# A change to a kernel

A Trainium2 kernel in raw Bass. Each change is traced through the code before it is run; then its result is given, and at the end why.

## The inputs

From the reference program:

~~~python
kernel_name = 'mk_seq_postln_d2_jaxref_r4_633cd6'
~~~

The reference program's inputs, by name, type and shape:

~~~text
L0_attn_x: float32 [4, 1024, 256]
L0_attn_A: float32 [16]
L0_attn_W_b: float32 [16, 256]
L0_attn_b_b: float32 [16]
L0_attn_W_c: float32 [256, 16]
L0_attn_b_c: float32 [256]
L0_attn_D: float32 [256]
L0_attn_W_t: float32 [1, 256]
L0_attn_b_t: float32 [1]
L0_attn_W_o: float32 [256, 256]
L0_attn_b_o: float32 [256]
L0_ffn_Wg: float32 [256, 8]
L0_ffn_W1: float32 [8, 256, 512]
L0_ffn_b1: float32 [8, 512]
L0_ffn_W2: float32 [8, 512, 256]
L0_ffn_b2: float32 [8, 256]
L1_attn_ln_w: float32 [256]
L1_attn_ln_b: float32 [256]
L1_attn_W_qkv: float32 [256, 768]
L1_attn_b_qkv: float32 [768]
L1_attn_W_proj: float32 [256, 256]
L1_attn_b_proj: float32 [256]
L1_ffn_w_gate: float32 [704, 256]
L1_ffn_w_up: float32 [704, 256]
L1_ffn_w_down: float32 [256, 704]
~~~

## The kernel

This version passes the check below. Parts that the changes do not touch are left out, as marked.

~~~python
from contextlib import ExitStack
import numpy as np
import concourse.bass as bass
from concourse import mybir
F32 = mybir.dt.float32
F32R = mybir.dt.float32r
U32 = mybir.dt.uint32
ALU = mybir.AluOpType
ACT = mybir.ActivationFunctionType
AX = mybir.AxisListType
P = 128
B, S, D = 4, 1024, 256
N = 16
TT = S // P
DC = D // P
HALF = 512
NH = S // HALF
E, HID = 8, 512
HC = HID // P
HEADS, DH = 16, 16
NP = HEADS // 2
NB = 4
CH = P // DH
KT = S // P
STACK = 3 * DH
MROWS = STACK + 2
ROW = 64
LEAD = 12
I = 704
IH = I // 2
BLK = 16
IC = (I + P - 1) // P
WP = 88
WT = I // WP
LN_EPS = 1e-5
STEP = float(2 ** 22 + 16)
BIG = 3.0e38
ST = 256
SA = ST // P
TILES = 2 * B * S // ST + E - 1
T2 = 2 * TT
NG = B * TT // T2
DW = D + E
COLS = TILES * SA
I32 = mybir.dt.int32
class Flow:
    def __init__(self, sem, per):
        self.sem, self.per, self.seen = sem, per, 0
    def inc(self, ins, times=1, by=1):
        ins.then_inc(self.sem, by)
        self.seen += times * by
    def wait(self, eng, b, n):
        eng.wait_ge(self.sem, b * self.per + n)
class Count:
    def __init__(self, sem):
        self.sem, self.seen = sem, 0
    def inc(self, ins, by=1):
        ins.then_inc(self.sem, by)
        self.seen += by
    def wait(self, eng, n):
        eng.wait_ge(self.sem, n)
def transformer(nc, xT, state_cols, WtT, WbT, Wc4, WoT, Dv, bo, sel, Wg, W1, b1, W2, b2, rev,
                lnw_d, lnb_d, Wqkv, bqkv_d, Wproj, bproj, w_gate, w_up, w_down, ident_d, out):
    ctx = ExitStack()
    with ctx:
        def sb(name, shape, dt=F32):
            return ctx.enter_context(nc.sbuf_tensor(name, shape, dt))
        def sem(name):
            return ctx.enter_context(nc.semaphore(name))
        ident = sb("ident", [P, P])
# ... lines 71 to 78 left out
        wqkv = sb("wqkv", [P, DC, 3 * D])
# ... lines 80 to 85 left out
        X = sb("X", [P, TT, D])
        XT = sb("XT", [P, DC, S])
        st = sb("st", [P, TT, 6])
        mv = sb("mv", [P, TT, 2])
        ve = sb("ve", [P, 2, TT])
# ... lines 91 to 114 left out
        which = sb("which", [P, B, 2, TT])
# ... lines 116 to 118 left out
        lane = sb("lane", [P, P])
        token = sb("token", [P, B * TT])
        lowi = sb("lowi", [P, B, 2, TT], U32)
        low = sb("low", [P, B, 2, TT])
# ... lines 123 to 137 left out
        V = sb("V", [P, KT, HEADS, 32])
        Pb = sb("Pb", [P, 2, 4, HALF])
        OT = sb("OT", [P, 4, S])
        MX = sb("MX", [P, 2, 2, TT, 2])
        NM = sb("NM", [P, 2, TT])
        NMs = sb("NMs", [P, 2, 2, TT], F32R)
        MR = sb("MR", [4 * TT, 2, P], F32R)
        ones = sb("ones", [2, S])
        rc = sb("rc", [P, 2, HEADS])
        R = OT[:, 0:2, :].rearrange("p g s -> p (g s)").rearrange("p (t d) -> p t d", t=TT)
# ... lines 148 to 168 left out
        lowhot = [entry(v, P) for v in (OTf[:, 0:2 * S], OTf[:, 2 * S:], Vf[:, 0:2 * S], Vf[:, 2 * S:])]
        highhot = [entry(v[:, 0:2 * TT * COLS], COLS) for v in (
            Khf, XT[:, :, :].rearrange("p c s -> p (c s)"), X[:, :, :].rearrange("p t d -> p (t d)"), Qhf)]
        GT = XT[:, 0, 0:HALF].rearrange("p (c o n) -> p c o n", c=DC, o=DC)
# ... lines 173 to 176 left out
        OP = OTf.rearrange("p (u n) -> p u n", u=NP)
        Ql = [OT[:, 3, :], Ql1[:, :]]
        Kl = [OT[:, 2, :], Kl1[:, :]]
        ZN = OTf[:, 2 * S:4 * S].rearrange("p (t d) -> p t d", t=TT)
        ON = [Pb[:, k, 0, 0:D] for k in range(2)]
        MT = XT
        XQ = Pf[0]
        XW = Pf[1][:, TT * D // 2:]
        SGb, Hb, qn_h, qm_h, HQ = (OTf[:, k * I:(k + 1) * I] for k in range(5))
        HT = Pf[1][:, 0:IC * P].rearrange("p (c n) -> p c n", c=IC)
# ... lines 187 to 189 left out
        PS = ctx.enter_context(nc.psum_tensor("PS", [P, 8, HALF], F32))
        def h_dram(name, shape):
            return nc.dram_tensor(name, shape, F32, kind="Internal").ap()
        x_mid = h_dram("x_mid", [B * S, D])
        y_slot = h_dram("y_slot", [TILES * ST, D])
        s_const = sem("s_const")
        s_pro = sem("s_pro")
        s_proA = sem("s_proA")
        s_scan = sem("s_scan")
        s_proT = sem("s_proT")
        s_wq = sem("s_wq")
        s_wld = sem("s_wld")
        s_late = sem("s_late")
        s_wqn = sem("s_wqn")
        s_wtr = sem("s_wtr")
        s_wev = sem("s_wev")
        s_one = sem("s_one")
        UN = 2 * TT * 2
        SLOTS = NP * UN + NP
        STK = 16 * 12
        flows = dict(
            **{f"gat{g}": 16 * 4 for g in range(4)}, xin=16, cp=1, svc=1, y1=TT, y2=TT,
            ve=3, rs=6, nm=3, zn=TT, xn=TT * 2, xd=TT, vm=1, trp=4 + 4, xt=4 + 4,
            qkp=8, qka=8, qkv=8, vp=TT, vv=TT, **{f"stk{k}": NP // NB * STK for k in range(NB)}, mrow=16 * 4 * NP,
            slp=SLOTS, sld=SLOTS, nms=NP,
            bp=2 * KT * NP, ex=2 * KT * NP, pv=KT * NP, ov=NP,
            op=TT // 2, on=TT, mp=TT, mt=TT, pr=TT, rr=TT,
            xq=2, gup=TT, sg=TT, hh=TT, hq=TT, htp=TT, htv=TT, dp=TT, dr=TT,
            outd=16, xfree=1, qsf=1, chain=0,
        )
        F = {k: Flow(sem("f_" + k), v) for k, v in flows.items()}
        CHAIN = 136
        F["chain"].per = CHAIN
        C = {k: Count(sem("c_" + k)) for k in (
            "l0", "ve", "rs", "nm", "xn", "lc", "rd", "df", "ee", "mk", "rk", "ah", "ix", "py", "mid0", "mid1",
            "tab", "b1", "w1a", "w1b", "w2a", "w2b", "xa", "xb", "xc", "b2a", "b2b", "wgs", "wgc", "gt", "gte", "gw", "hm", "ht", "hte", "hw",
            "tp", "te", "hp", "hr", "yp", "ye", "sta", "stb")}
        spare = {k: sem("s_held_" + k) for k in ("sp", "pool", "act", "dve", "pe")}
        def hold(eng, name):
            eng.sem_inc(spare[name], 1)
        def tile_of(n):
            return n // 2 + TT // 2 * (n % 2)
        def unit_slot(n):
            return n + max(0, n - 4) // UN
        def turn_slot(p):
            return UN * (p + 1) + 4 + p if p + 1 < NP else SLOTS - 1
        def slot_bank(i):
            return (4, 5, 6, 0, 1, 2)[i % 6] if i < UN else 4 + (i - UN) % 3
        def slot_free(i):
            before = [k for k in range(max(0, i - 8), i) if slot_bank(k) == slot_bank(i)]
            return before[-1] + 1 if before else 0
        block = ctx.enter_context(nc.Block())
        wt_sb = Vf[:, 0:64].rearrange("p (c n) -> p c n", c=DC)
# ... lines 243 to 248 left out
        WN = [Khf[0:WP, :].rearrange("p (t k) -> p t k", t=WT),
# ... lines 250 to 261 left out
        N_CONST, N_LATE = 16 * 10, 16 * 8
        N_TURNS = (4, 8, len(turns))
        w_tile = [12 + n for n in range(4)] + [22 + n for n in range(4)] + [32 + n for n in range(6)]
        @block.sync
        def _(sp):
            def load(dst, src, done=s_const):
                sp.dma_start(dst, src).then_inc(done, 16)
            load(wt_sb, WtT.rearrange("(c p) n -> p c n", p=P))
            load(wb_sb, WbT.rearrange("(c p) n -> p c n", p=P))
# ... lines 271 to 275 left out
            load(sel_sb[:, :], sel)
            load(ident[:, :], ident_d)
            load(wg_sb[:, :, :], Wg.rearrange("(c p) n -> p c n", p=P))
            for b in range(B):
                sp.dma_start(xTb[b], xT.rearrange("(c p) s -> p c s", p=P)[:, :, b * S:(b + 1) * S]).then_inc(s_wq, 16)
            load(b1_sb[:, :], b1, s_late)
            load(rev_sb[:, :, :], rev.rearrange("p (t e) -> p t e", t=TT), s_late)
            load(lnw[:, :], lnw_d, s_late)
            load(lnb[:, :], lnb_d, s_late)
            load(wqkv[:, :, :], Wqkv.rearrange("(c p) n -> p c n", p=P), s_late)
            load(bqkv[:, :], bqkv_d, s_late)
            load(wproj[:, :, :], Wproj.rearrange("(c p) n -> p c n", p=P), s_late)
            load(bproj_sb[:, :], bproj, s_late)
            def load_ffn(w, src):
                sp.dma_start(WN[w], src.rearrange("(t p) k -> p t k", p=WP if w < 2 else P)).then_inc(s_wld, 16)
            for b in range(B):
                C["xn"].wait(sp, TT * (b + 1))
                C[f"mid{b % 2}"].inc(sp.dma_start(x_mid[b * S:(b + 1) * S, :].rearrange("(t p) d -> p t d", p=P), Xa[b % 2]), by=16)
            C["tab"].wait(sp, 1)
            def load_w1(k):
                e = sp.value_load(tab[0:1, k:k + 1], min_val=0, max_val=E - 1)
                if k >= 2:
                    C["hp"].wait(sp, HC * (k - 1))
                C["w1a" if k % 2 == 0 else "w1b"].inc(sp.dma_start(
                    W1t[k % 2], W1[bass.ds(e, 1), :, :].rearrange("o (c p) n -> p (o c) n", p=P)), by=16)
                return e
            def load_w2(k, e):
                if k >= 2:
                    C["yp"].wait(sp, SA * (k - 1))
                if k == 0:
                    C["ix"].wait(sp, 2)
                C["w2a" if k % 2 == 0 else "w2b"].inc(sp.dma_start(
                    W2t[k % 2], W2[bass.ds(e, 1), :, :].rearrange("o (c p) n -> p (o c) n", p=P)), by=16)
                if k >= 2:
                    C["ye"].wait(sp, k - 1)
                C["b2a" if k % 2 == 0 else "b2b"].inc(sp.dma_start(
                    b2t[k % 2], b2[bass.ds(e, 1), :].to_broadcast([P, D])), by=16)
            def store_y(k):
                C["ye"].wait(sp, k + 1)
                C["sta" if k % 2 == 0 else "stb"].inc(sp.dma_start(
                    y_slot[k * ST:(k + 1) * ST, :].rearrange("(a p) d -> p a d", p=P), Ym[k % 2]), by=16)
            e_now = load_w1(0)
            for k in range(TILES):
                if k + 1 < TILES:
                    e_next = load_w1(k + 1)
                load_w2(k, e_now)
                e_now = e_next
                if k == 0:
                    for q in range(2):
                        C[f"mid{q}"].wait(sp, 16 * B // 2)
                    for w, src in enumerate((w_gate, w_up, w_down)):
                        load_ffn(w, src)
                if k >= 2:
                    store_y(k - 2)
            store_y(TILES - 2)
            store_y(TILES - 1)
            sp.wait_ge(s_wev, len(turns))
            sp.wait_ge(s_one, 1)
            for k in range(NB):
                for a in range(2):
                    sp.dma_start(Ks[ROW * a + STACK:ROW * a + MROWS, k, :].bitcast(F32), ones[:, :]).then_inc(s_one, 16)
            with sp.Fori(0, B) as b:
                for p in range(NP):
# ... lines 339 to 343 left out
                    for a in range(2):
# ... lines 345 to 347 left out
                        ql, kl = Ql[c][r:r + DH, :].bitcast(F32), Kl[c][r:r + DH, :].bitcast(F32)
                        for row, (qp, kp) in enumerate(((qh, kh), (ql, kh), (qh, kl))):
                            for dst, src in ((Qs, qp), (Ks, kp)):
                                at = ROW * a + row * DH
                                F[f"stk{k}"].inc(sp.dma_start(dst[at:at + DH, k, :].bitcast(F32), src), by=16)
                F["xn"].wait(sp, b, 2 * TT)
                F["xd"].wait(sp, b, TT)
                hold(sp, "sp")
                F["outd"].inc(sp.dma_start(out.rearrange("(n p) d -> p n d", p=P)[:, bass.ds(b * TT, TT), :],
                                           X[:, :, :]), by=16)
                F["outd"].wait(sp, b, 16)
                sp.sem_inc(F["xfree"].sem, 1)
                F["xfree"].seen += 1
            sp.wait_ge(F["outd"].sem, 16 * B)
        @block.gpsimd
        def _(pool):
            pool.memset(ones[:, :], 1.0).then_inc(s_one, 1)
            for q in range(2):
                C[f"mid{q}"].wait(pool, 16 * B // 2)
            C["ix"].wait(pool, 2)
            for k in range(TILES):
                if k >= 3:
                    C["tp"].wait(pool, k - 2)
                for a in range(SA):
                    C[("xa", "xb", "xc")[k % 3]].inc(pool.indirect_dma_start(
                        Xm[k % 3][:, a, :], None, x_mid[:, :], bass.IndirectOffsetOnAxis(idx[:, SA * k + a:SA * k + a + 1], 0)), by=16)
            C["sta"].wait(pool, 16 * ((TILES + 1) // 2))
            C["stb"].wait(pool, 16 * (TILES // 2))
            C["py"].wait(pool, 1)
            with pool.Fori(0, B) as b:
                F["qsf"].wait(pool, b, 1)
                hold(pool, "pool")
                F["xin"].inc(pool.dma_start(
                    Xin, x_mid.rearrange("(n p) d -> p n d", p=P)[:, bass.ds(b * TT, TT), :]), by=16)
                F["cp"].inc(pool.tensor_copy(posb[:, :, :], posy[:, bass.ds(b, 1), :, :].rearrange("p o k t -> p (o k) t")))
                F["cp"].wait(pool, b, 1)
                hold(pool, "pool")
                for t in range(TT):
                    for k, dst in enumerate((Y1, Y2)):
                        F[f"gat{t // 2}"].inc(pool.indirect_dma_start(
                            dst[:, t, :], None, y_slot[:, :], bass.IndirectOffsetOnAxis(posb[:, k, t:t + 1], 0)), by=16)
                F["y2"].wait(pool, b, TT)
                F["zn"].wait(pool, b, 1)
                hold(pool, "pool")
                F["vm"].inc(pool.memset(V[:, :, :, DH:32], 1.0))
                for p in range(NP):
                    F["sld"].wait(pool, b, turn_slot(p) + 1)
                    if p >= NB:
                        F["bp"].wait(pool, b, 2 * KT * (p - NB + 1))
                    hold(pool, "pool")
                    for a in range(2):
                        for hl in range(2):
                            r, at = ROW * a + STACK + hl, (2 * a + hl) * TT
                            F["mrow"].inc(pool.dma_start(
                                Qs[r:r + 1, p % NB, :].rearrange("o (t q) -> o t q", t=TT).bitcast(F32),
                                MR[at:at + TT, p % 2, :].bitcast(F32)), by=16)
            pool.wait_ge(s_one, 1 + 16 * 2 * NB)
        @block.scalar
        def _(act):
# ... lines 407 to 426 left out
            def normalise(h):
                b, q = h // 2, h // 2 % 2
                C["ve"].wait(act, h + 1)
                C["rs"].inc(act.activation(lnv[:, 0, 0:4], ve[:, 0, 0:4], ACT.Ln))
                C["rs"].wait(act, 2 * h + 1)
                C["rs"].inc(act.activation(y0[:, 0, 0:4], lnv[:, 0, 0:4], ACT.Exp, scale=-0.5))
                C["nm"].wait(act, h + 1)
                if b >= 2 and h % 2 == 0:
                    C[f"mid{q}"].wait(act, 16 * (b // 2))
# ... lines 436 to 439 left out
            for h in range(2 * B):
                normalise(h)
                if h in (4, 7):
                    C["df"].wait(act, 1 + h // 7)
                    C["ee"].inc(act.activation(r1[:, 5, :], r1[:, 4, :], ACT.Exp))
            act.wait_ge(s_late, N_LATE)
            def x_turned(k):
                C["tp"].wait(act, k + 1)
                if k >= 2:
                    C["hp"].wait(act, HC * (k - 1))
                C["te"].inc(act.activation(XTm[k % 2], PS[:, 0, :].rearrange("p (c n) -> p c n", c=DC), ACT.Copy))
# ... lines 451 to 466 left out
            def evac_o(p):
                F["pv"].wait(act, b, KT * (p + 1))
                F["ov"].inc(act.activation(OP[:, p, :], PS[:, 7, :], ACT.Copy))
            with act.Fori(0, B) as b:
                def ln_root(i, w):
                    F["ve"].wait(act, b, i + 1)
                    F["rs"].inc(act.activation(lnv[:, 0:w, :], ve[:, 0:w, :], ACT.Ln))
                    F["rs"].wait(act, b, 2 * i + 1)
                    F["rs"].inc(act.activation(y0[:, 0:w, :], lnv[:, 0:w, :], ACT.Exp, scale=-0.5))
                    F["nm"].wait(act, b, i + 1)
                def scaled(dst, src, w, t):
                    return act.activation(dst[:, t, :], src[:, t, :], ACT.Identity, scale=rstd[:, w, t:t + 1],
                                          bias=nmr[:, w, t:t + 1])
                def turned(base, scale=None):
                    for u in range(4):
                        c, th = u // 2, u % 2
                        F["trp"].wait(act, b, base + u + 1)
                        dst = XT[:, c, th * HALF:(th + 1) * HALF]
                        if scale is None:
                            ins = act.activation(dst, PS[:, u, :], ACT.Copy)
                        else:
                            ins = act.activation(dst, PS[:, u, :], ACT.Identity, scale=lnw[:, c:c + 1],
                                                 bias=lnb[:, c:c + 1])
                        F["xt"].inc(ins)
# ... lines 491 to 530 left out
                def turned_half(th):
                    for c in range(DC):
                        F["trp"].wait(act, b, 4 + 2 * th + c + 1)
                        F["xt"].inc(act.activation(XT[:, c, th * HALF:(th + 1) * HALF], PS[:, 4 * th + c, :], ACT.Copy))
                turned_half(0)
                act.preload_act_table_set("silu_and_others")
                def silu(t):
                    F["gup"].wait(act, b, t + 1)
                    if t:
                        F["hh"].wait(act, b, t)
                    F["sg"].inc(act.activation(SGb.rearrange("p (a n) -> p a n", a=2), PS[:, 0:2, 0:IH], ACT.Silu))
# ... lines 542 to 557 left out
        def _(pe):
# ... lines 559 to 598 left out
            def state_out(h):
                b = h // 2
                if h >= 2:
                    C["lc"].wait(pe, h - 1)
                for q in range(4):
                    if h >= 2:
                        C["xn"].wait(pe, 4 * (h - 2) + q + 1)
                    t = 4 * (h % 2) + q
                    o = PS[:, t, 0:DW]
                    for c in range(DC):
                        pe.matmul(o, xTb[b][:, c, t * P:(t + 1) * P], Gm[:, c, :], start=(c == 0), stop=False)
                    C["l0"].inc(pe.matmul(o, hh_sb[:, t * P:(t + 1) * P], Hz[:, b, :], start=False, stop=True))
            def ranks(g):
                h = 4 + 2 * g
                C["mk"].wait(pe, g + 1)
                C["xn"].wait(pe, 4 * h + 2)
                C["lc"].wait(pe, h + 1)
                m2 = M2[:, :, :].rearrange("p e t -> p (e t)")
                pe.matmul(PS[:, 0, DW:DW + E * T2], below[:, :], m2, start=True, stop=True)
                C["rk"].inc(pe.matmul(PS[:, 1, DW:DW + E * T2], ones_sq[:, :], m2, start=True, stop=True))
            for h in range(2 * B):
                if h == 6:
                    ranks(0)
                    C["rd"].wait(pe, 1)
                state_out(h)
            ranks(1)
            for b in range(B):
                C["ah"].wait(pe, b + 1)
                for n in range(2 * TT):
                    ins = pe.matmul(PS[:, 3, 0:COLS], lowhot[b][:, n, :], highhot[b][:, n, :],
                                    start=(b == 0 and n == 0), stop=(b == B - 1 and n == 2 * TT - 1))
            C["ix"].inc(ins)
            pe.wait_ge(s_late, N_LATE)
            def x_turn(k):
                pe.wait_ge(C[("xa", "xb", "xc")[k % 3]].sem, 16 * SA * (k // 3 + 1))
                if k:
                    C["te"].wait(pe, k)
                for c in range(DC):
                    for a in range(SA):
                        ins = pe.transpose(PS[:, 0, c * ST + a * P:c * ST + (a + 1) * P], Xm[k % 3][:, a, c * P:(c + 1) * P], ident[:, :])
                C["tp"].inc(ins)
            def first_layer(k):
                C["te"].wait(pe, k + 1)
                pe.wait_ge(C["w1a" if k % 2 == 0 else "w1b"].sem, 16 * (k // 2 + 1))
                for hc in range(HC):
                    if k >= 2:
                        C["hr"].wait(pe, HC * (k - 2) + hc // 2 * 2 + 2)
                    for c in range(DC):
                        ins = pe.matmul(PS[:, 2 + 2 * (k % 2) + hc // 2, hc % 2 * ST:(hc % 2 + 1) * ST],
                                        W1t[k % 2][:, c, hc * P:(hc + 1) * P], XTm[k % 2][:, c, :],
                                        start=(c == 0), stop=(c == DC - 1))
                    C["hp"].inc(ins)
            def second_layer(k):
                C["hr"].wait(pe, HC * (k + 1))
                pe.wait_ge(C["w2a" if k % 2 == 0 else "w2b"].sem, 16 * (k // 2 + 1))
                if k >= 2:
                    C["ye"].wait(pe, k - 1)
                for a in range(SA):
                    for hc in range(HC):
                        ins = pe.matmul(PS[:, 6 + k % 2, a * D:(a + 1) * D], HTm[k % 2][:, hc, a * P:(a + 1) * P],
                                        W2t[k % 2][:, hc, :], start=(hc == 0), stop=(hc == HC - 1))
                    C["yp"].inc(ins)
# ... lines 661 to 677 left out
            with pe.Fori(0, B) as b:
                def turn(src, base, wait):
                    for u in range(4):
                        c, th = u // 2, u % 2
                        for q in range(4):
                            t = 4 * th + q
                            if c == 0 and wait is not None:
                                F["zn"].wait(pe, b, wait + t + 1)
                            ins = pe.transpose(PS[:, u, q * P:(q + 1) * P], src[:, t, c * P:(c + 1) * P], ident[:, :])
                        F["trp"].inc(ins)
# ... lines 688 to 697 left out
                def values(t):
                    if t >= 2:
                        F["vv"].wait(pe, b, t - 1)
                    for kc in range(DC):
                        ins = pe.matmul(PS[:, 3 + 4 * (t % 2), 0:D], XT[:, kc, t * P:(t + 1) * P], wqkv[:, kc, 2 * D:3 * D],
                                        start=(kc == 0), stop=(kc == DC - 1))
                    F["vp"].inc(ins)
                def score_max(n):
                    p, r = n // UN, n % UN
                    t, kh, a = r // 4, r % 4 // 2, r % 2
                    if r == 0:
                        F[f"stk{p % NB}"].wait(pe, b, (p // NB + 1) * STK)
                    i = unit_slot(n)
                    if slot_free(i):
                        F["sld"].wait(pe, b, slot_free(i))
                    rows = slice(ROW * a, ROW * a + STACK)
                    F["slp"].inc(pe.matmul(PS[:, slot_bank(i), :], Qs[rows, p % NB, t * P:(t + 1) * P],
                                           Ks[rows, p % NB, kh * HALF:(kh + 1) * HALF], start=True, stop=True))
                def turn_max(p):
                    i = turn_slot(p)
                    F["nms"].wait(pe, b, p + 1)
                    F["sld"].wait(pe, b, slot_free(i))
                    F["slp"].inc(pe.transpose(PS[0:4 * TT, slot_bank(i), 0:P],
                                              NMs[:, :, :, :].rearrange("p a k t -> p (a k t)").bitcast(F32), ident[:, :]))
                issued = [0]
                def maxima(upto):
                    while issued[0] < min(upto, NP * UN):
                        n = issued[0]
                        if n >= UN + 4 and n % UN == 4:
                            turn_max(n // UN - 1)
                        score_max(n)
                        issued[0] += 1
                        if issued[0] == NP * UN:
                            turn_max(NP - 1)
                def transposed_scores(p, kt, qh):
                    n = 2 * (KT * p + kt) + qh
                    if n >= 2:
                        F["ex"].wait(pe, b, n - 1)
                    for a in range(2):
                        rows = slice(ROW * a, ROW * a + MROWS)
                        ins = pe.matmul(PS[:, 2 * qh + a, :], Ks[rows, p % NB, kt * P:(kt + 1) * P],
                                        Qs[rows, p % NB, qh * HALF:(qh + 1) * HALF], start=True, stop=True)
                    F["bp"].inc(ins)
                def weigh(m):
                    p, kt = m // KT, m % KT
                    if kt == 0 and p:
                        F["ov"].wait(pe, b, p)
                    F["ex"].wait(pe, b, 2 * m + 2)
                    for qh in range(2):
                        for a in range(2):
                            j = 2 * a + qh
                            ins = pe.matmul(PS[32 * j:32 * j + 32, 7, :], V[:, kt, 2 * p + a, :], Pb[:, kt % 2, 2 * qh + a, :],
                                            start=(kt == 0), stop=(kt == KT - 1), skip_group_check=True)
                    F["pv"].inc(ins)
# ... lines 752 to 772 left out
                def heads_turn(i):
                    if i >= 2:
                        F["on"].wait(pe, b, 2 * i - 2)
                    for p in range(NP):
                        ins = pe.transpose(PS[:, 2 * (i % 2) + p // 4, p % 4 * P:(p % 4 + 1) * P],
                                           OP[:, p, i * P:(i + 1) * P], ident[:, :])
                    F["op"].inc(ins)
                def project(n):
                    t = tile_of(n)
                    F["mt"].wait(pe, b, n + 1)
                    if n >= 2:
                        F["rr"].wait(pe, b, n - 1)
                    o = PS[:, 6 + n % 2, 0:D]
                    for c in range(DC):
                        pe.matmul(o, MT[:, c, t * P:(t + 1) * P], wproj[:, c, :], start=(c == 0), stop=False)
                    F["pr"].inc(pe.matmul(o, ones_row[:, :], bproj_sb[:, :], start=False, stop=True))
# ... lines 789 to 802 left out
                def turn_half(th):
                    F["xq"].wait(pe, b, th + 1)
                    for c in range(DC):
                        for q in range(4):
                            ins = pe.transpose(PS[:, 4 * th + c, q * P:(q + 1) * P], XQv[:, 4 * th + q, c * P:(c + 1) * P], ident[:, :])
                        F["trp"].inc(ins)
                def gate_up(t):
                    if t:
                        F["hh"].wait(pe, b, t)
                    for w, wT in enumerate((wgT, wuT)):
                        for a in range(2):
                            for c in range(DC):
                                ins = pe.matmul(PS[:, 2 * w + a, 0:IH], XT[:, c, t * P:(t + 1) * P],
                                                wT[:, c, a * IH:(a + 1) * IH], start=(c == 0), stop=(c == DC - 1))
                    F["gup"].inc(ins)
                def down(t):
                    F["htv"].wait(pe, b, t + 1)
                    if t >= 2:
                        F["dr"].wait(pe, b, t - 1)
                    for c in range(IC):
                        k = min(P, I - c * P)
                        ins = pe.matmul(PS[:, 6 + t % 2, 0:D], HT[0:k, c, :], wdT[0:k, c, :],
                                        start=(c == 0), stop=(c == IC - 1))
                    F["dp"].inc(ins)
# ... lines 827 to 843 left out
        def _(dve):
            cnt = [0]
            def pro(ins):
                cnt[0] += 1
                ins.then_inc(s_pro, 1)
                dve.wait_ge(s_pro, cnt[0])
# ... lines 850 to 884 left out
            def norm(h):
                for q in range(4):
                    C["l0"].wait(dve, 4 * h + q + 1)
                    ins = dve.bn_stats(st[:, q, :], PS[:, 4 * (h % 2) + q, 0:D])
                pro(ins)
                for q in range(4):
                    ins = dve.bn_aggr(mv[:, q, :], st[:, q, :])
                pro(ins)
                C["ve"].inc(dve.tensor_scalar(ve[:, 0, 0:4], mv[:, 0:4, 1], LN_EPS, None, ALU.add))
                C["lc"].inc(dve.tensor_copy(rt[:, 0, 4 * (h % 4):4 * (h % 4) + 4, :], PS[:, 4 * (h % 2):4 * (h % 2) + 4, D:DW]))
                C["rs"].wait(dve, 2 * h + 2)
                r = rsA[:, 4 * (h % 4):4 * (h % 4) + 4]
                pro(dve.tensor_tensor(yt[:, 0, 0:4], y0[:, 0, 0:4], y0[:, 0, 0:4], ALU.mult))
                pro(dve.tensor_tensor(yt[:, 0, 0:4], yt[:, 0, 0:4], ve[:, 0, 0:4], ALU.mult))
                pro(dve.tensor_scalar(yt[:, 0, 0:4], yt[:, 0, 0:4], -0.5, 1.5, ALU.mult, ALU.add))
                pro(dve.tensor_tensor(r, yt[:, 0, 0:4], y0[:, 0, 0:4], ALU.mult))
                C["nm"].inc(dve.scalar_tensor_tensor(nmA[:, 4 * (h % 4):4 * (h % 4) + 4], mv[:, 0:4, 0], -1.0, r, ALU.mult, ALU.mult))
# ... lines 902 to 906 left out
            def choose(g):
                C["lc"].wait(dve, 4 * (g + 1))
                for k in range(2):
                    L = a(0) if k == 0 else a(3)
# ... lines 911 to 918 left out
                C["mk"].inc(dve.tensor_tensor(M2[:, :, :].rearrange("p e t -> p t e"), a(4), a(5), ALU.add))
                pro(dve.tensor_tensor(one(4), one(1), one(0), ALU.subtract))
                C["df"].inc(dve.tensor_tensor(one(4), one(4), rsA[:, :], ALU.mult))
            def place(g):
                C["rk"].wait(dve, g + 1)
                pro(dve.tensor_tensor_scan(run[:, :], keep[:, :], PS[:, 1, DW:DW + E * T2], 0.0, ALU.mult, ALU.add))
                C["rd"].inc(dve.tensor_tensor(rank[:, :], PS[:, 0, DW:DW + E * T2], run[:, :], ALU.add))
                C["rd"].wait(dve, g + 1)
                pro(dve.tensor_tensor(et(rank), et(rank), count[:, :].unsqueeze(2).to_broadcast([P, E, T2]), ALU.add))
                pro(dve.tensor_tensor(count[:, :], count[:, :], et(run)[:, :, T2 - 1], ALU.add))
                for k in range(2):
                    pro(dve.tensor_tensor(pick[:, k, :, :], et(rank).rearrange("p e t -> p t e"), a(4 + k), ALU.mult))
                bb = slice(2 * g, 2 * g + 2)
                for k in range(2):
                    pro(dve.tensor_copy(which[:, bb, k, :], one(2 + k).rearrange("p (b t) -> p b t", t=TT)))
                    pro(dve.tensor_reduce(posr[:, bb, k, :], pick[:, k, :, :].rearrange("p (b t) e -> p b t e", t=TT), AX.X, ALU.add))
                pro(dve.tensor_copy(lowi[:, bb, :, :], posr[:, bb, :, :]))
                pro(dve.tensor_scalar(lowi[:, bb, :, :], lowi[:, bb, :, :], P - 1, None, ALU.bitwise_and))
                pro(dve.tensor_copy(low[:, bb, :, :], lowi[:, bb, :, :]))
            def weights(g):
                C["ee"].wait(dve, g + 1)
                bb = slice(2 * g, 2 * g + 2)
                w = lambda k: one(k).rearrange("p (b t) -> p b t", t=TT)
                pro(dve.tensor_scalar(one(6), one(5), 1.0, None, ALU.add))
                pro(dve.reciprocal(sv[:, bb, 0, :], w(6)))
                pro(dve.tensor_tensor(sv[:, bb, 1, :], w(5), sv[:, bb, 0, :], ALU.mult))
            def low_hot(b):
                for k in range(2):
                    for t in range(TT):
                        ins = dve.tensor_scalar(lowhot[b][:, k * TT + t, :], lane[:, :], low[:, b, k, t:t + 1],
                                                token[:, b * TT + t:b * TT + t + 1], ALU.is_equal, ALU.mult)
                pro(ins)
            def high_hot(b):
                n = 2 * TT
                if b >= 2:
                    C[f"mid{b % 2}"].wait(dve, 16 * B // 2)
                C["ah"].inc(dve.tensor_tensor(highhot[b], lane[:, 0:COLS].unsqueeze(1).to_broadcast([P, n, COLS]),
                                              high[:, b, :, :].rearrange("p k t -> p (k t)").unsqueeze(2).to_broadcast([P, n, COLS]),
                                              ALU.is_equal))
            for h in range(4):
                norm(h)
                if h == 0:
                    dve.wait_ge(s_late, N_LATE)
            choose(0)
            norm(4)
            place(0)
            norm(5)
            low_hot(0)
            norm(6)
            norm(7)
            weights(0)
            choose(1)
            place(1)
            ke = lambda v: v.unsqueeze(1).to_broadcast([P, TILES, E])
            kk = lane[:, 0:TILES].unsqueeze(2).to_broadcast([P, TILES, E])
            NB16 = S * B // ST
            pro(dve.tensor_tensor(full[:, :, :], count[:, :].unsqueeze(2).to_broadcast([P, E, NB16]),
# ... lines 976 to 983 left out
            flat = lambda v: v[:, :, :, :].rearrange("p b k t -> p (b k t)")
            pro(dve.tensor_tensor(wide, flat(which).unsqueeze(2).to_broadcast([P, entries, E]), te(rev_sb[:, 0, :]), ALU.is_equal))
            pro(dve.tensor_tensor(wide, wide, te(shift[:, :]), ALU.mult))
            pro(dve.tensor_reduce(flat(which), wide, AX.X, ALU.add))
            pro(dve.tensor_tensor(flat(posr), flat(posr), flat(which), ALU.add))
            pro(dve.tensor_copy(flat(posy), flat(posr)))
            C["py"].seen += 1
            dve.sem_inc(C["py"].sem, 1)
            pro(dve.tensor_scalar(flat(lowi), flat(posy), 7, None, ALU.logical_shift_right))
            pro(dve.tensor_copy(flat(high), flat(lowi)))
            high_hot(0)
            pro(dve.tensor_tensor(past[:, :, :], ke(upto[:, :]), kk, ALU.is_le))
            pro(dve.tensor_reduce(tv[:, :], past[:, :, 0:E - 1], AX.X, ALU.add))
            pro(dve.tensor_copy(tab[:, :], tv[0:1, :]))
            dve.sem_inc(C["tab"].sem, 1)
            for b in range(1, B):
                low_hot(b)
                high_hot(b)
            weights(1)
            pro(dve.tensor_tensor(hot[:, :, 1:E - 1], past[:, :, 0:E - 2], past[:, :, 1:E - 1], ALU.subtract))
            pro(dve.tensor_scalar(hot[:, :, 0], past[:, :, 0], -1.0, 1.0, ALU.mult, ALU.add))
            pro(dve.tensor_copy(hot[:, :, E - 1], past[:, :, E - 2]))
            C["ix"].wait(dve, 1)
            C["ix"].inc(dve.tensor_copy(idx[:, :], PS[:, 3, 0:COLS]))
            for e in range(E):
                dst = tmp1 if e else b1t
                pro(dve.tensor_tensor(dst[:, :, :], hot[:, :, e].unsqueeze(2).to_broadcast([P, TILES, HC]),
                                      b1_sb[:, e * HC:(e + 1) * HC].unsqueeze(1).to_broadcast([P, TILES, HC]), ALU.mult))
                if e:
                    pro(dve.tensor_tensor(b1t[:, :, :], b1t[:, :, :], tmp1[:, :, :], ALU.add))
            dve.sem_inc(C["b1"].sem, 1)
            def quant(src, parts, n, dst, xn, m):
                nb = n // BLK
                v3 = lambda t: t.rearrange("p (k w) -> p k w", w=BLK)
                bc = lambda t: t[0:parts, 0:nb].unsqueeze(2).to_broadcast([parts, nb, BLK])
                yield dve.tensor_reduce(qmx[0:parts, 0:nb], v3(src), AX.X, ALU.max, apply_absolute_value=True)
                yield dve.tensor_scalar(qsc[0:parts, 0:nb], qmx[0:parts, 0:nb], 1.0 / 6.0, 1e-12, ALU.mult, ALU.max)
                yield dve.tensor_scalar(qmx[0:parts, 0:nb], qsc[0:parts, 0:nb], 1.0 + 2.0 ** -22, None, ALU.mult)
                yield dve.reciprocal(qin[0:parts, 0:nb], qmx[0:parts, 0:nb])
                yield dve.tensor_tensor(v3(xn), v3(src), bc(qin), ALU.mult)
                yield dve.tensor_scalar(m.bitcast(U32), xn.bitcast(U32), 0x7FFFFFFF, None, ALU.bitwise_and)
                yield dve.tensor_scalar(m, m, 1.0, STEP, ALU.max, ALU.mult)
                yield dve.tensor_tensor(xn, xn, m, ALU.add)
                yield dve.tensor_tensor(xn, xn, m, ALU.subtract)
                yield dve.tensor_tensor(v3(dst), v3(xn), bc(qsc), ALU.mult)
            def weight_quant():
                dve.wait_ge(s_wld, 16 * 3)
                for w in range(3):
                    parts, n = (WP, WT * D) if w < 2 else (P, DC * I)
                    flat = WN[w].rearrange("p t k -> p (t k)")
                    for h in range(2):
                        sl = flat[:, h * n // 2:(h + 1) * n // 2]
                        for ins in quant(sl, parts, n // 2, sl, WQ1[0:parts, 0:n // 2], WQ2[0:parts, 0:n // 2]):
                            pro(ins)
                            yield
                    dve.sem_inc(s_wqn, 1)
            later = weight_quant()
            for k in range(TILES):
                for _ in range(2):
                    next(later, None)
                C["yp"].wait(dve, SA * (k + 1))
                dve.wait_ge(C["b2a" if k % 2 == 0 else "b2b"].sem, 16 * (k // 2 + 1))
                if k >= 2:
                    dve.wait_ge(C["sta" if k % 2 == 0 else "stb"].sem, 16 * (k // 2))
                C["ye"].inc(dve.tensor_tensor(Ym[k % 2], PS[:, 6 + k % 2, :].rearrange("p (a d) -> p a d", a=SA),
                                              b2t[k % 2].unsqueeze(1).to_broadcast([P, SA, D]), ALU.add))
# ... lines 1050 to 1052 left out
            with dve.Fori(0, B) as b:
                links = [0]
                def link(ins):
                    links[0] += 1
                    F["chain"].inc(ins)
                    F["chain"].wait(dve, b, links[0])
                def statistics(src, ready):
                    for t in range(TT):
                        if ready:
                            ready(t)
                        ins = dve.bn_stats(st[:, t, :], src[:, t, :])
                        if t % 4 == 3:
                            link(ins)
                            hold(dve, "dve")
                            for q in range(t - 3, t + 1):
                                ins = dve.bn_aggr(mv[:, q, :], st[:, q, :])
                    link(ins)
                def layer_norm(i, src, ready, w=1):
                    statistics(src, ready)
                    if w == 2:
                        link(dve.tensor_scalar(ve[:, 1, :], mv[:, :, 1], 1.0 + LN_EPS, LN_EPS * LN_EPS, ALU.mult, ALU.add))
                    F["ve"].inc(dve.tensor_scalar(ve[:, 0, :], mv[:, :, 1], LN_EPS, None, ALU.add))
                    F["rs"].wait(dve, b, 2 * i + 2)
                    if i:
                        F["xn"].wait(dve, b, TT // 2 * (i + 1))
                    link(dve.tensor_tensor(yt[:, 0:w, :], y0[:, 0:w, :], y0[:, 0:w, :], ALU.mult))
                    link(dve.tensor_tensor(yt[:, 0:w, :], yt[:, 0:w, :], ve[:, 0:w, :], ALU.mult))
                    link(dve.tensor_scalar(yt[:, 0:w, :], yt[:, 0:w, :], -0.5, 1.5, ALU.mult, ALU.add))
                    link(dve.tensor_tensor(rstd[:, 0:w, :], yt[:, 0:w, :], y0[:, 0:w, :], ALU.mult))
                    F["nm"].inc(dve.scalar_tensor_tensor(nmr[:, 0:w, :], mv[:, :, 0].unsqueeze(1).to_broadcast([P, w, TT]), -1.0,
                                                         rstd[:, 0:w, :], ALU.mult, ALU.mult))
# ... lines 1084 to 1106 left out
                def row_maxima(lo, hi):
                    for n in range(lo, hi):
                        p, r = n // UN, n % UN
                        t, kh, a = r // 4, r % 4 // 2, r % 2
                        i = unit_slot(n)
                        F["slp"].wait(dve, b, i + 1)
                        F["sld"].inc(dve.tensor_reduce(MX[:, p % 2, a, t, kh:kh + 1], PS[:, slot_bank(i), :], AX.X, ALU.max))
                def negated_maxima(p):
                    F["sld"].wait(dve, b, unit_slot(UN * (p + 1) - 1) + 1)
                    link(dve.tensor_reduce(NM[:, :, :], MX[:, p % 2, :, :, :], AX.X, ALU.max, negate=True))
                    link(dve.tensor_copy(NMs[:, :, 0, :], NM[:, :, :]))
                    F["nms"].inc(dve.tensor_tensor(NMs[:, :, 1, :], NM[:, :, :], NMs[:, :, 0, :].bitcast(F32), ALU.subtract))
                def maxima_rows(p):
                    i = turn_slot(p)
                    F["slp"].wait(dve, b, i + 1)
                    if p >= 2:
                        F["mrow"].wait(dve, b, 16 * 4 * (p - 1))
                    F["sld"].inc(dve.tensor_copy(MR[:, p % 2, :], PS[0:4 * TT, slot_bank(i), 0:P]))
# ... lines 1125 to 1132 left out
                def proj_add(n):
                    t = tile_of(n)
                    F["pr"].wait(dve, b, n + 1)
                    if n == 0:
                        F["xn"].wait(dve, b, TT)
                    F["rr"].inc(dve.scalar_tensor_tensor(R2[:, t, :], X[:, t, :], 2.0, PS[:, 6 + n % 2, 0:D],
                                                         ALU.mult, ALU.add))
                def ffn_add(t):
                    F["dp"].wait(dve, b, t + 1)
                    F["dr"].inc(dve.tensor_tensor(R2[:, t, :], PS[:, 6 + t % 2, 0:D], X[:, t, :], ALU.add))
# ... lines 1143 to 1151 left out
                    F["on"].inc(dve.tensor_tensor(ON[n % 2].rearrange("p (h d) -> p h d", d=DH), heads[:, :, qh, 0:DH],
                                                  rc[:, qh, :].unsqueeze(2).to_broadcast([P, HEADS, DH]), ALU.mult))
# ... lines 1154 to 1161 left out
                for h in range(2):
                    (F["xn"] if h else F["xd"]).wait(dve, b, TT // 2 * (1 + 2 * h))
                    sl = slice(h * n, (h + 1) * n)
                    if h:
# ... lines 1166 to 1194 left out
def kernel(L0_attn_x, L0_attn_A, L0_attn_W_b, L0_attn_b_b, L0_attn_W_c, L0_attn_b_c, L0_attn_D, L0_attn_W_t,
# ... lines 1196 to 1203 left out
    pad = lambda a: np.tile(np.concatenate([np.broadcast_to(f(a), (N,)), zeros(N)]), B)
    first = np.tile(np.concatenate([zeros(N), np.ones(N, np.float32)]), B)
    arrays = dict(
# ... lines 1207 to 1220 left out
        rev=np.tile(np.arange(E, 0, -1, dtype=np.float32), (P, TT)),
# ... lines 1222 to 1227 left out
        w_gate=f(L1_ffn_w_gate),
        w_up=f(L1_ffn_w_up),
        w_down=f(L1_ffn_w_down),
# ... lines 1231 to 1234 left out
    handles = {k: nc.dram_tensor(k, v.shape, F32, kind="ExternalInput").ap() for k, v in arrays.items()}
    out = nc.dram_tensor("out", (B * S, D), F32, kind="ExternalOutput").ap()
# ... lines 1237 to 1240 left out
~~~

## The check

Each version is built for the chip and then run in the instruction-level simulator with its race detector on. The run must end, and the outputs must be finite and agree with the reference within bounds. A version can fail by a data race, a semaphore race, a deadlock, NaN or inf, wrong values, a read of memory that it has not written, or a refusal by the build. The simulator fills memory that was never written with NaN and refuses most reads of bytes that still belong to an earlier tile. The race detector takes semaphore waits and drains, with what follows from them, as order. Queue order serves between TensorE's matmuls and transposes, except in the row-tile case below; on another engine it does not order a compute instruction's write after an earlier compute instruction's read, whatever the distance. It also counts as data races, when nothing orders them, two engines on one PSUM bank and 32-partition quadrant, reads included; two matmuls from different row tiles of one tiling mode into one bank and quadrant; and two Pool instructions in which different Q7 cores both read or both write the same 16 partitions, the cores being counted from each operand's start partition. A wait on an engine's compute instruction covers its earlier compute instructions. Most reads of SBUF or PSUM bytes last written under another tensor's name are refused, padding included.

## Change 1, to the kernel above

~~~diff
--- before.py
+++ after.py
@@ -198,7 +198,7 @@
         s_scan = sem("s_scan")
         s_proT = sem("s_proT")
         s_wq = sem("s_wq")
-        s_wld = sem("s_wld")
+        s_wld = [sem(f"s_wld{w}") for w in range(3)]
         s_late = sem("s_late")
         s_wqn = sem("s_wqn")
         s_wtr = sem("s_wtr")
@@ -221,7 +221,7 @@
         CHAIN = 136
         F["chain"].per = CHAIN
         C = {k: Count(sem("c_" + k)) for k in (
-            "l0", "ve", "rs", "nm", "xn", "lc", "rd", "df", "ee", "mk", "rk", "ah", "ix", "py", "mid0", "mid1",
+            "l0", "ve", "rs", "nm", "xn", "lc", "rd", "df", "ee", "mk", "rk", "ah", "lw", "lh", "ix", "py", "mid0", "mid1",
             "tab", "b1", "w1a", "w1b", "w2a", "w2b", "xa", "xb", "xc", "b2a", "b2b", "wgs", "wgc", "gt", "gte", "gw", "hm", "ht", "hte", "hw",
             "tp", "te", "hp", "hr", "yp", "ye", "sta", "stb")}
         spare = {k: sem("s_held_" + k) for k in ("sp", "pool", "act", "dve", "pe")}
@@ -287,7 +287,7 @@
             load(wproj[:, :, :], Wproj.rearrange("(c p) n -> p c n", p=P), s_late)
             load(bproj_sb[:, :], bproj, s_late)
             def load_ffn(w, src):
-                sp.dma_start(WN[w], src.rearrange("(t p) k -> p t k", p=WP if w < 2 else P)).then_inc(s_wld, 16)
+                sp.dma_start(WN[w], src.rearrange("(t p) k -> p t k", p=WP if w < 2 else P)).then_inc(s_wld[w], 16)
             for b in range(B):
                 C["xn"].wait(sp, TT * (b + 1))
                 C[f"mid{b % 2}"].inc(sp.dma_start(x_mid[b * S:(b + 1) * S, :].rearrange("(t p) d -> p t d", p=P), Xa[b % 2]), by=16)
@@ -320,13 +320,12 @@
                     e_next = load_w1(k + 1)
                 load_w2(k, e_now)
                 e_now = e_next
-                if k == 0:
+                if k >= 2:
+                    store_y(k - 2)
+                if k in (1, 4, 7):
                     for q in range(2):
                         C[f"mid{q}"].wait(sp, 16 * B // 2)
-                    for w, src in enumerate((w_gate, w_up, w_down)):
-                        load_ffn(w, src)
-                if k >= 2:
-                    store_y(k - 2)
+                    load_ffn(k // 3, (w_gate, w_up, w_down)[k // 3])
             store_y(TILES - 2)
             store_y(TILES - 1)
             sp.wait_ge(s_wev, len(turns))
@@ -362,6 +361,13 @@
         @block.gpsimd
         def _(pool):
             pool.memset(ones[:, :], 1.0).then_inc(s_one, 1)
+            C["lw"].wait(pool, 1)
+            for b in range(2):
+                for k in range(2):
+                    for t in range(TT):
+                        ins = pool.tensor_scalar(lowhot[b][:, k * TT + t, :], lane[:, :], low[:, b, k, t:t + 1],
+                                                 token[:, b * TT + t:b * TT + t + 1], ALU.is_equal, ALU.mult)
+            C["lh"].inc(ins)
             for q in range(2):
                 C[f"mid{q}"].wait(pool, 16 * B // 2)
             C["ix"].wait(pool, 2)
@@ -608,6 +614,9 @@
                     for c in range(DC):
                         pe.matmul(o, xTb[b][:, c, t * P:(t + 1) * P], Gm[:, c, :], start=(c == 0), stop=False)
                     C["l0"].inc(pe.matmul(o, hh_sb[:, t * P:(t + 1) * P], Hz[:, b, :], start=False, stop=True))
+            def warm(n, bank):
+                for _ in range(n):
+                    ins = pe.matmul(PS[:, bank, :], ident[:, :], wqkv[:, 0, 0:HALF], start=True, stop=True)
             def ranks(g):
                 h = 4 + 2 * g
                 C["mk"].wait(pe, g + 1)
@@ -616,19 +625,21 @@
                 m2 = M2[:, :, :].rearrange("p e t -> p (e t)")
                 pe.matmul(PS[:, 0, DW:DW + E * T2], below[:, :], m2, start=True, stop=True)
                 C["rk"].inc(pe.matmul(PS[:, 1, DW:DW + E * T2], ones_sq[:, :], m2, start=True, stop=True))
+            pe.wait_ge(s_late, N_LATE)
             for h in range(2 * B):
                 if h == 6:
                     ranks(0)
                     C["rd"].wait(pe, 1)
                 state_out(h)
             ranks(1)
+            warm(14, 2)
+            C["lh"].wait(pe, 1)
             for b in range(B):
                 C["ah"].wait(pe, b + 1)
                 for n in range(2 * TT):
                     ins = pe.matmul(PS[:, 3, 0:COLS], lowhot[b][:, n, :], highhot[b][:, n, :],
                                     start=(b == 0 and n == 0), stop=(b == B - 1 and n == 2 * TT - 1))
             C["ix"].inc(ins)
-            pe.wait_ge(s_late, N_LATE)
             def x_turn(k):
                 pe.wait_ge(C[("xa", "xb", "xc")[k % 3]].sem, 16 * SA * (k // 3 + 1))
                 if k:
@@ -935,6 +946,9 @@
                 pro(dve.tensor_copy(lowi[:, bb, :, :], posr[:, bb, :, :]))
                 pro(dve.tensor_scalar(lowi[:, bb, :, :], lowi[:, bb, :, :], P - 1, None, ALU.bitwise_and))
                 pro(dve.tensor_copy(low[:, bb, :, :], lowi[:, bb, :, :]))
+                if g == 0:
+                    dve.sem_inc(C["lw"].sem, 1)
+                    C["lw"].seen += 1
             def weights(g):
                 C["ee"].wait(dve, g + 1)
                 bb = slice(2 * g, 2 * g + 2)
@@ -963,7 +977,6 @@
             norm(4)
             place(0)
             norm(5)
-            low_hot(0)
             norm(6)
             norm(7)
             weights(0)
@@ -996,7 +1009,8 @@
             pro(dve.tensor_reduce(tv[:, :], past[:, :, 0:E - 1], AX.X, ALU.add))
             pro(dve.tensor_copy(tab[:, :], tv[0:1, :]))
             dve.sem_inc(C["tab"].sem, 1)
-            for b in range(1, B):
+            high_hot(1)
+            for b in range(2, B):
                 low_hot(b)
                 high_hot(b)
             weights(1)
@@ -1027,8 +1041,8 @@
                 yield dve.tensor_tensor(xn, xn, m, ALU.subtract)
                 yield dve.tensor_tensor(v3(dst), v3(xn), bc(qsc), ALU.mult)
             def weight_quant():
-                dve.wait_ge(s_wld, 16 * 3)
                 for w in range(3):
+                    dve.wait_ge(s_wld[w], 16)
                     parts, n = (WP, WT * D) if w < 2 else (P, DC * I)
                     flat = WN[w].rearrange("p t k -> p (t k)")
                     for h in range(2):
~~~

### Trace

1. Hunks in order.
 - `s_wld` becomes three semaphores; counts `lw` and `lh` are new.
 - `load_ffn(w)` increments `s_wld[w]`; the three loads into `WN` move from k == 0 to k in (1, 4, 7), after `store_y(k - 2)`.
 - Pool gains 32 `tensor_scalar` writes of `lowhot[0]` and `lowhot[1]` (both halves of `OTf`), after `lw`, before `lh`.
 - PE gains `warm(14, 2)` on bank 2 and a wait on `lh`; its `s_late` wait moves ahead of `state_out`.
 - DVE increments `lw` in `place(0)`, loses `low_hot(0)` and `low_hot(1)`, keeps `high_hot(1)`.
 - `weight_quant` waits on `s_wld[w]` for each w.

2. Semaphore room. Counting the printed names gives 14 under `s_`, 54 flows, 46 counts and 5 held ones, 119 in all. The Trainium skill's overview gives 256 on the core, of which some are reserved, so the four net additions likely fit.

3. Loads against `weight_quant`: can DVE wait for a load that itself waits for DVE? At tile 0 the first `next(later)` reaches `dve.wait_ge(s_wld[0], 16)` before `ye` is incremented once.
 - Sync at k = 0 runs `load_w1(1)` and `load_w2(0)`, the latter waiting on `ix` 2, which DVE passed earlier.
 - Sync at k = 1 runs `load_w1(2)`, waiting on `hp` ≥ HC·1 = 4, then `load_w2(1)` with no wait because k < 2. No `store_y` is issued, as k < 2.
 - `mid0` and `mid1` ≥ 32 were met before the gathers, and `load_ffn(0)` is issued.
 - `hp` 4 comes from `first_layer(0)`, which needs `te` 1 and `w1a`, with no `hr` term for k < 2. `te` 1 needs `tp` 1 and so the Pool gather after `ix` 2.
 None of these needs `ye` 1, so tile 0 proceeds. The full PE loop is in left-out lines, but its earlier order has to produce `hp` 4 before `yp` 2 in any case.

4. Middle and last loads. `quant` yields 10 times, twice per w, so w takes 20 steps, ten tiles at two per tile.
 - w = 1 starts at tile 10. Its load is issued at sync k = 4, after `load_w1(5)` (`hp` 16), `load_w2(4)` (`yp` 6, `ye` 3) and `store_y(2)` (`ye` 3). DVE has passed `ye` 10 by then.
 - w = 2 starts at tile 20. Its load follows `store_y(5)`, needing `ye` 6.
 - TILES = 32 + 7 = 39, so 78 steps cover 60. The indices k // 3 are 0, 1, 2 for 1, 4, 7.
 Each semaphore has one 16-increment and one threshold of 16, so no partial completions of two loads mix, the hazard that the Trainium skill's DMA page warns of. That part neither hangs nor races.

5. Are the bytes of `WN` free at the later load? `WN[0]` lies in `Khf`, shared with `highhot[0]`. The PE read of it ends at `ix` 1, and sync has passed `ix` ≥ 2 in `load_w2(0)` before any `load_ffn`. Moving a load later on the same queue loses no wait, and the consumer waits for each w. The order holds.

6. Pool operands. `low[:, 0:2]` is written by `pro(dve.tensor_copy(low[:, bb, :, :], lowi[:, bb, :, :]))`, where `pro` waits for completion on `s_pro`; only then does `dve.sem_inc(C["lw"].sem, 1)` run. Hence `lw` ≥ 1 means the copy landed. `place(1)` writes `low[:, 2:4]`, other bytes. `lane` and `token` are initialised in left-out lines. The whole Pool block is printed and does not write them, so some other engine or a load does, and DVE formerly read them without a wait of its own inside `low_hot`.

7. Legality on Pool. All operands are in SBUF, fp32, start at partition 0 and span 128 rows; scalars are [P, 1] of one dtype. No PSUM operand appears. Every instruction has core k on its own 16 partitions, writing a distinct [P, 128] slice: n = k·8 + t runs 0..15, at 512 B each. The consecutive-instruction hazard of the Trainium skill's GPSIMD page concerns partitions of a different core, absent here.

8. Consumption. `C["lh"].inc(ins)` sits on the last of the 32, and a wait on it covers the earlier ones. PE waits `lh` 1 before b = 0, so `lowhot[0]` and `lowhot[1]` are written. For b = 0 `ah` 1 comes from `high_hot(0)`, for b = 1 `ah` 2 from `high_hot(1)`, for b = 2, 3 from the loop, whose `low_hot` still precedes `high_hot` with `pro`. The increments of `ah` remain four.

9. Could the earlier writes hit bytes of `OTf` still in use? `lowhot[0]` used to be written after `norm(5)`, which waits `l0` up to 24. Now it follows `rk` 1, and PE issues `ranks(0)` after `state_out(5)`, so the same matmuls are covered. `lowhot[1]`, `OTf[:, 2 * S:]`, was written after `norm(7)` and is now written while `state_out(6)` and `state_out(7)` may run. Whether `xTb[3]` or a prologue temporary lies there is decided by left-out lines. No printed line puts one there. This stays an open risk, not a finding.

10. `lh` as a possible cycle: Pool waits `lw`, DVE reaches it after `rk` 1, PE gives `rk` 1 in `ranks(0)` before any `lh` wait. Pool's next waits, `mid` and `ix`, come only after it has incremented `lh`. There is no loop.

11. `warm(14, 2)`: is bank 2 free? `state_out(6)` wrote t = 2 there, and ACT reads it in `normalise(6)`. `ranks(1)` waits `xn` ≥ 26, whereas q = 2 finishes at 27, so that wait alone is too small. However `mk` 2 comes from `choose(1)`, after `norm(7)`, which waits `rs` ≥ 16. The sixteenth `rs` is the Exp of `normalise(7)`, after all of `normalise(6)` on ACT, and a wait on an engine's compute instruction covers its earlier compute instructions. DVE's reads of bank 2 end by `lc` 7. That closes the bank. `place(1)` reads banks 0 and 1 only.

12. Operands of `warm`: `ident` [128,128] and `wqkv[:, 0, 0:HALF]` [128,512], fp32, output 2 KiB, exactly one bank. `wqkv` arrives under `s_late`, and PE now waits 128 before `state_out`; `ident` is loaded ahead under `s_const`, whose PE wait is not printed, but it precedes on the sync queue only. `state_out` and the transposes need the constants too, and DVE's left-out prologue must have consumed them. Bank 2 is next written by `first_layer(0)` with `start=True`, in PE order.

13. Moving the `s_late` wait up: the eight loads on sync precede sync's first `xn` wait, so 8 × 16 = 128 is reached without PE.

14. Weighing. Values are unchanged, waits balance, and the new semaphores each have one producer. The riskiest new accesses are the early Pool write of `lowhot[1]`, whose aliases are partly unseen, and `warm` on bank 2, closed by `C["rs"].wait(dve, 2 * h + 2)` in `norm(7)` through `mk` 2. The forecast is that the version passes; a data race through a hidden alias of `OTf` is the main alternative.

Verdict before the run: it passes the check (chance of passing: 77 in 100).

### Result

The version passed the check. It also gave the right result on a Trainium2 chip.

## Why change 1 passed

A near version failed with a semaphore race:

~~~text
SemaphoreRace: DVE (I-7904) waits for semaphore $106 s_wld >= 32, which can be met by SP (I-219) (incremented it to 32) and also by SP (I-297) (incremented it to 48): on hardware the wait may pass after either.
~~~

From that version to this one:

~~~diff
--- before.py
+++ after.py
@@ -199,5 +199,5 @@
         s_proT = sem("s_proT")
         s_wq = sem("s_wq")
-        s_wld = sem("s_wld")
+        s_wld = [sem(f"s_wld{w}") for w in range(3)]
         s_late = sem("s_late")
         s_wqn = sem("s_wqn")
@@ -288,5 +288,5 @@
             load(bproj_sb[:, :], bproj, s_late)
             def load_ffn(w, src):
-                sp.dma_start(WN[w], src.rearrange("(t p) k -> p t k", p=WP if w < 2 else P)).then_inc(s_wld, 16)
+                sp.dma_start(WN[w], src.rearrange("(t p) k -> p t k", p=WP if w < 2 else P)).then_inc(s_wld[w], 16)
             for b in range(B):
                 C["xn"].wait(sp, TT * (b + 1))
@@ -1043,5 +1043,5 @@
             def weight_quant():
                 for w in range(3):
-                    dve.wait_ge(s_wld, 16 * (w + 1))
+                    dve.wait_ge(s_wld[w], 16)
                     parts, n = (WP, WT * D) if w < 2 else (P, DC * I)
                     flat = WN[w].rearrange("p t k -> p (t k)")
~~~

The change spreads the three FFN weight loads over tiles 1, 4 and 7 and lets `weight_quant` begin on each weight as it arrives, where the old code waited once for `16 * 3`. That is the place where it could most easily have broken: three DMAs, the last two of which can be in flight together, consumed one by one. The lines that keep it right are `s_wld = [sem(f"s_wld{w}") for w in range(3)]`, `.then_inc(s_wld[w], 16)` and `dve.wait_ge(s_wld[w], 16)`. Each semaphore gets one increment of 16 and one threshold of 16, so only one load can meet each wait.

The near version kept one `s_wld` and waited for `16 * (w + 1)`. Its message names the wait for 32, reached by SP I-219 (to 32) but also satisfied by SP I-297 (to 48): no line ordered the third load's increment after DVE's wait for the second load or after the second load's increment. The rule comes from the message. The Trainium skill's DMA page supplies the chip's side: a DMA's engines, up to 16, finish independently, so with two DMAs in flight sharing a semaphore a threshold can pass before the earlier one has fully landed. The near version's chip behaviour is not run.

The trace in hindsight. The forecast was right. Step 4 decided it: "Each semaphore has one 16-increment and one threshold of 16", tied there to mixed completions of two loads. Step 2's count holds for the new version: 14 names under `s_` counting the three `s_wld`, 46 counts with `lw` and `lh`, 54 flows (4 `gat`, 4 `stk` and 46 others) and 5 held ones, 119 in all; the old one prints 12 and 44. The total stays below the 256 on the core, of which some are reserved. The pass settles, for the simulator, step 9's doubt about `lowhot[1]`, and the origins of `lane` and `token` and PE's wait for `ident` in steps 6 and 12, which rested on left-out lines; the chip run adds a right result. Step 11's closing through `mk` 2 rests partly on the partly unseen `choose` and `normalise`.

To carry over. When one wait for a group of DMAs is split into a wait per DMA, check that each increment a wait does not count is ordered after that wait or after the increments it counts, or avoid the question, for example through one semaphore per load in flight.
